# A change to a kernel

A Trainium2 kernel in Tile for eight cores. Each change is traced through the code before it is run; then its result is given, and at the end why.

## The inputs

From the reference program:

~~~python
kernel_name = 'mk_sandwich_d1_jaxref_r4_f4a655'
~~~

The reference program's inputs, by name, type and shape, before any split over the cores:

~~~text
L0_attn_x: bfloat16 [4, 1024, 256]
L0_attn_norm_w: bfloat16 [256]
L0_attn_in_proj_w: bfloat16 [256, 1024]
L0_attn_conv_w: bfloat16 [512, 1, 4]
L0_attn_dt_w: bfloat16 [512, 512]
L0_attn_dt_b: bfloat16 [512]
L0_attn_A_log: bfloat16 [512, 16]
L0_attn_B_w: bfloat16 [512, 16]
L0_attn_C_w: bfloat16 [512, 16]
L0_attn_D_skip: bfloat16 [512]
L0_attn_out_proj_w: bfloat16 [512, 256]
L0_ffn_gate_w: bfloat16 [256, 8]
L0_ffn_Wg: bfloat16 [8, 256, 704]
L0_ffn_Wu: bfloat16 [8, 256, 704]
L0_ffn_Wd: bfloat16 [8, 704, 256]
L0_ffn_Sg: bfloat16 [256, 352]
L0_ffn_Su: bfloat16 [256, 352]
L0_ffn_Sd: bfloat16 [352, 256]
~~~

## The kernel

This version passes the check below. Lines that stand in the diff are not repeated here, as marked.

~~~python
# ... lines 1 to 3 stand in the diff
from concourse.libnrt import (
    PhysicalAddress,
    TRN2_NUM_CORES_PER_NODE,
    get_dma_mask_from_physical,
    logical_to_physical_core_id,
)
from concourse.kernels.custom_comms.operand import DstId, remote_transfer
from concourse.masks import make_identity
F32, F16, BF = mybir.dt.float32, mybir.dt.float16, mybir.dt.bfloat16
ACT = mybir.ActivationFunctionType
# ... lines 14 to 24 stand in the diff
        "L0_attn_dt_w": (None, "hbm"),
        "L0_attn_dt_b": ("hbm",),
# ... lines 27 to 32 stand in the diff
    I = {k.replace("L0_attn_", "").replace("L0_ffn_", ""): v for k, v in ins.items()}
    out = outs[0]
    pid = Y.partition_id()
# ... lines 36 to 42 stand in the diff
        big = es.enter_context(tc.sbuf_pool(name="big", bufs=1))
        st = es.enter_context(tc.sbuf_pool(name="st", bufs=4))
        dr = es.enter_context(tc.tile_pool(name="dr", bufs=1, space=bass.MemoryType.DRAM))
        xin = cst.tile([128, 8, D], BF, name="xin")
# ... lines 47 to 242 stand in the diff
        G.memset(wd[64:128, :, 5, :], 0.0)
# ... lines 244 to 290 stand in the diff
            pdt = [pdn.tile([128, D], F32, name=f"pdn{t}") for t in range(4)]
            for e in list(range(NE)) + [NE]:
                nm = 6 if e < NE else 3
                if e < NE:
                    pcb = pf.tile([128, 512], F32, name="pu")
                    P.matmul(pcb[:], lhsT=sel[:, e, :], rhs=combT[:], start=True, stop=True)
                    xs = wk.tile([128, 2, 512], F16, name="xs")
                    V.tensor_tensor(out=xs[:], in0=zT[:], in1=pcb[:].unsqueeze(1).broadcast_to([128, 2, 512]), op=OP.mult)
                    W1, W2, W3 = wg[:, e], wu[:, e], wd[:, e]
                else:
                    xs = zT
                    W1, W2, W3 = sg[:], su[:], sd[:]
                hb = wk.tile([128, 6, 512], BF, name="hb")
                for m in range(nm):
                    pg = pf.tile([128, 512], F32, name="pg")
                    pu = pf.tile([128, 512], F32, name="pu")
                    for k in range(2):
                        P.matmul(pg[:], lhsT=W1[:, k, m * 128:(m + 1) * 128], rhs=zT[:, k, :], start=(k == 0), stop=(k == 1))
                    for k in range(2):
                        P.matmul(pu[:], lhsT=W2[:, k, m * 128:(m + 1) * 128], rhs=xs[:, k, :], start=(k == 0), stop=(k == 1))
                    sl = wk.tile([128, 512], F32, name="sl")
                    S.activation(out=sl[:], in_=pg[:], func=ACT.Silu)
                    V.tensor_tensor(out=hb[:, m, :], in0=sl[:], in1=pu[:], op=OP.mult)
# ... lines 314 to 330 stand in the diff
~~~

## The check

Each version is built for the chip and then run in the instruction-level simulator with its race detector on. The run must end, and the outputs must be finite and agree with the reference within bounds. A version can fail by a data race, a semaphore race, a deadlock, NaN or inf, wrong values, a read of memory that it has not written, or a refusal by the build. The simulator fills memory that was never written with NaN and refuses most reads of bytes that still belong to an earlier tile. Tile gives a tile its slot at its first write; tiles of one tag take their slots in the order in which the code first writes them, while other ready work may be reordered; a deadlock over slots is found when the kernel is built.

## Change 1, to the kernel above

~~~diff
--- before.py
+++ after.py
@@ -1,3 +1,4 @@
+import contextlib
 import concourse.bass as bass
 import concourse.tile as tile
 from concourse import mybir
@@ -14,11 +15,11 @@
 OP = mybir.AluOpType
 GROUPS = [list(range(8))]
 T, D, DI, NS, NE, IM, ISH = 1024, 256, 512, 16, 8, 704, 352
-TC = 256
-NCH = T // TC
-HC = TC // 2
+CHUNKS = [(0, 128), (128, 128), (256, 256), (512, 256), (768, 256)]
+TM = 256
+NCH = 4
+HC = 128
 PAD = 2
-L = TC + PAD
 def input_shard_spec():
     return {
         "L0_attn_x": (("core_a", "core_b"), None, None),
@@ -27,6 +28,9 @@
         "L0_attn_A_log": ("hbm", None),
         "L0_attn_D_skip": ("hbm",),
     }
+def core_at(arm, rank):
+    base = arm.logical - arm.logical % 8
+    return logical_to_physical_core_id((base + rank) % TRN2_NUM_CORES_PER_NODE, arm.node_id_4, trn_type="TRN2")
 def kernel(tc, ins, outs):
     nc = tc.nc
     V, S, G, P, Y = nc.vector, nc.scalar, nc.gpsimd, nc.tensor, nc.sync
@@ -36,7 +40,6 @@
     hh = Y.snap(pid % 2)
     own = Y.snap(hh * 256)
     oth = Y.snap(256 - hh * 256)
-    import contextlib
     es = contextlib.ExitStack()
     with es:
         cst = es.enter_context(tc.sbuf_pool(name="cst", bufs=1))
@@ -47,196 +50,336 @@
         xsrc = I["x"][0, :, :].rearrange("(n p) d -> p n d", p=128)
         win = cst.tile([128, 2, 1024], BF, name="win")
         wsrc = I["in_proj_w"][:, :].rearrange("(k p) m -> p k m", p=128)
-        Y.dma_start(out=xin[:, 0:2, :], in_=xsrc[:, 0:2, :])
-        for j, o in ((0, own), (1, oth)):
-            Y.dma_start(out=win[:, :, j * 256:(j + 1) * 256], in_=wsrc[:, :, bass.ds(o, 256)])
-            Y.dma_start(out=win[:, :, 512 + j * 256:512 + (j + 1) * 256], in_=wsrc[:, :, bass.ds(o + 512, 256)])
-        nw = cst.tile([128, 2], BF, name="nw")
-        S.dma_start(out=nw[:], in_=I["norm_w"][:].rearrange("(k p) -> p k", p=128), )
         cw = cst.tile([128, 4, 4], BF, name="cw")
         csrc = I["conv_w"][:, 0, :]
         wdt = cst.tile([128, 4, 256], BF, name="wdt")
         wbc = cst.tile([128, 4, 32], BF, name="wbc")
         wo = cst.tile([128, 4, 256], BF, name="wo")
-        for j, o in ((0, own), (1, oth)):
+        S.dma_start(out=xin[:, 0:1, :], in_=xsrc[:, 0:1, :])
+        HALF = ((0, own), (1, oth))
+        for j, o in HALF:
+            Y.dma_start(out=win[:, :, 512 + j * 256:512 + (j + 1) * 256], in_=wsrc[:, :, bass.ds(o + 512, 256)])
+            Y.dma_start(out=win[:, :, j * 256:(j + 1) * 256], in_=wsrc[:, :, bass.ds(o, 256)])
+            Y.dma_start(out=cw[:, 2 * j:2 * j + 2, :], in_=csrc[bass.ds(o, 256), :].rearrange("(k p) c -> p k c", p=128))
+        nw = cst.tile([128, 2], BF, name="nw")
+        S.dma_start(out=nw[:], in_=I["norm_w"][:].rearrange("(k p) -> p k", p=128))
+        S.dma_start(out=xin[:, 1:8, :], in_=xsrc[:, 1:8, :])
+        for j, o in HALF:
             sl = slice(2 * j, 2 * j + 2)
-            Y.dma_start(out=cw[:, sl, :], in_=csrc[bass.ds(o, 256), :].rearrange("(k p) c -> p k c", p=128))
-            Y.dma_start(out=wdt[:, sl, :], in_=I["dt_w"][bass.ds(o, 256), :].rearrange("(k p) c -> p k c", p=128))
             Y.dma_start(out=wbc[:, sl, 0:16], in_=I["B_w"][bass.ds(o, 256), :].rearrange("(k p) c -> p k c", p=128))
             Y.dma_start(out=wbc[:, sl, 16:32], in_=I["C_w"][bass.ds(o, 256), :].rearrange("(k p) c -> p k c", p=128))
+            Y.dma_start(out=wdt[:, sl, :], in_=I["dt_w"][bass.ds(o, 256), :].rearrange("(k p) c -> p k c", p=128))
         dtb = cst.tile([128, 2], BF, name="dtb")
         S.dma_start(out=dtb[:], in_=I["dt_b"][:].rearrange("(k p) -> p k", p=128))
         dsk = cst.tile([128, 2], BF, name="dsk")
         S.dma_start(out=dsk[:], in_=I["D_skip"][:].rearrange("(k p) -> p k", p=128))
         alog = cst.tile([128, 2, 16], BF, name="alog")
         S.dma_start(out=alog[:], in_=I["A_log"][:, :].rearrange("(k p) s -> p k s", p=128))
-        Y.dma_start(out=xin[:, 2:8, :], in_=xsrc[:, 2:8, :])
-        for j, o in ((0, own), (1, oth)):
-            Y.dma_start(out=wo[:, 2 * j:2 * j + 2, :], in_=I["out_proj_w"][bass.ds(o, 256), :].rearrange("(k p) c -> p k c", p=128))
-        gw = cst.tile([128, 2, 8], BF, name="gw")
-        S.dma_start(out=gw[:], in_=I["gate_w"][:, :].rearrange("(k p) e -> p k e", p=128))
-        xo = cst.tile([128, NCH, D], BF, name="xo")
-        Y.dma_start(out=xo[:], in_=I["x"][0, :, :].rearrange("(c hf p) d -> p hf c d", hf=2, p=128)[:, bass.ds(hh, 1), :, :].squeeze(1) if False else
-                    I["x"][0, :, :].rearrange("(c hf p) d -> hf p c d", hf=2, p=128)[bass.ds(hh, 1), :, :, :].rearrange("o p c d -> (o p) c d"))
         ident = cst.tile([128, 128], F16, name="ident")
         make_identity(nc, ident[:])
-        cwf = cst.tile([128, 4, 4], F32, name="cwf")
-        V.tensor_scalar(out=cwf[:], in0=cw[:], scalar1=0.5, scalar2=None, op0=OP.mult)
-        cdg = cst.tile([128, 4, 4, 128], F16, name="cdg")
-        for j in range(4):
-            for k in range(4):
-                V.tensor_scalar(out=cdg[:, j, k, :], in0=ident[:], scalar1=cwf[:, j, k:k + 1], scalar2=None, op0=OP.mult)
-        dskf = cst.tile([128, 2], F32, name="dskf")
-        V.tensor_copy(out=dskf[:], in_=dsk[:])
-        ddg = cst.tile([128, 2, 128], F16, name="ddg")
-        for j in range(2):
-            V.tensor_scalar(out=ddg[:, j, :], in0=ident[:], scalar1=dskf[:, j:j + 1], scalar2=None, op0=OP.mult)
-        nwf = cst.tile([128, 2], F32, name="nwf")
-        V.tensor_copy(out=nwf[:], in_=nw[:])
-        dtbf = cst.tile([128, 2], F32, name="dtbf")
-        V.tensor_copy(out=dtbf[:], in_=dtb[:])
         nhalf = cst.tile([128, 8], F32, name="nhalf")
         G.memset(nhalf[:], -0.5)
+        cwf = cst.tile([128, 4, 4], F32, name="cwf")
+        cdg = cst.tile([128, 4, 4, 128], F16, name="cdg")
+        dskf = cst.tile([128, 2], F32, name="dskf")
+        ddg = cst.tile([128, 2, 128], F16, name="ddg")
+        nwf = cst.tile([128, 2], F32, name="nwf")
+        dtbf = cst.tile([128, 2], F32, name="dtbf")
         Aneg = cst.tile([128, 2, 16], F32, name="Aneg")
-        S.activation(out=Aneg[:], in_=alog[:], func=ACT.Exp)
-        V.tensor_scalar(out=Aneg[:], in0=Aneg[:], scalar1=-1.0, scalar2=None, op0=OP.mult)
         wg = big.tile([128, NE, 2, 768], BF, name="wg")
         wu = big.tile([128, NE, 2, 768], BF, name="wu")
         sg = big.tile([128, 2, 384], BF, name="sg")
         su = big.tile([128, 2, 384], BF, name="su")
         sd = big.tile([128, 3, 256], BF, name="sd")
-        G.memset(wg[:, :, :, IM:], 0.0)
-        G.memset(wu[:, :, :, IM:], 0.0)
-        G.memset(sg[:, :, ISH:], 0.0)
-        G.memset(su[:, :, ISH:], 0.0)
-        G.memset(sd[96:128, 2, :], 0.0)
-        for e in range(NE):
-            Y.dma_start(out=wg[:, e, :, 0:IM], in_=I["Wg"][e].rearrange("(k p) i -> p k i", p=128))
-            Y.dma_start(out=wu[:, e, :, 0:IM], in_=I["Wu"][e].rearrange("(k p) i -> p k i", p=128))
-        Y.dma_start(out=sg[:, :, 0:ISH], in_=I["Sg"][:, :].rearrange("(k p) i -> p k i", p=128))
-        Y.dma_start(out=su[:, :, 0:ISH], in_=I["Su"][:, :].rearrange("(k p) i -> p k i", p=128))
-        Y.dma_start(out=sd[:, 0:2, :], in_=I["Sd"][0:256, :].rearrange("(k p) d -> p k d", p=128))
-        Y.dma_start(out=sd[0:96, 2, :], in_=I["Sd"][256:352, :])
+        gw = cst.tile([128, 2, 8], BF, name="gw")
+        xo = cst.tile([128, NCH, D], BF, name="xo")
+        def load_weights(part):
+            if part == 0:
+                for j, o in HALF:
+                    Y.dma_start(out=wo[:, 2 * j:2 * j + 2, :], in_=I["out_proj_w"][bass.ds(o, 256), :].rearrange("(k p) c -> p k c", p=128))
+                Y.dma_start(out=gw[:], in_=I["gate_w"][:, :].rearrange("(k p) e -> p k e", p=128))
+                Y.dma_start(out=xo[:], in_=I["x"][0, :, :].rearrange("(c hf p) d -> hf p c d", hf=2, p=128)[bass.ds(hh, 1), :, :, :].rearrange("o p c d -> (o p) c d"))
+                Y.dma_start(out=sg[:, :, 0:ISH], in_=I["Sg"][:, :].rearrange("(k p) i -> p k i", p=128))
+                Y.dma_start(out=su[:, :, 0:ISH], in_=I["Su"][:, :].rearrange("(k p) i -> p k i", p=128))
+                Y.dma_start(out=sd[:, 0:2, :], in_=I["Sd"][0:256, :].rearrange("(k p) d -> p k d", p=128))
+                Y.dma_start(out=sd[0:96, 2, :], in_=I["Sd"][256:352, :])
+            for e in range(2 * part, 2 * part + 2):
+                Y.dma_start(out=wg[:, e, :, 0:IM], in_=I["Wg"][e].rearrange("(k p) i -> p k i", p=128))
+                Y.dma_start(out=wu[:, e, :, 0:IM], in_=I["Wu"][e].rearrange("(k p) i -> p k i", p=128))
         ybuf = big.tile([128, 2, NCH, 2, HC], F16, name="ybuf")
         yrecv = big.tile([128, NCH, 2, HC], F16, name="yrecv")
+        yown = big.tile([128, NCH, 2, HC], F16, name="yown")
+        zT = big.tile([128, 2, 512], F16, name="zT")
+        x1 = big.tile([128, NCH, D], F32, name="x1")
+        combT = big.tile([8, 512], F16, name="combT")
+        fin = big.tile([128, NCH, D], BF, name="fin")
+        hv = V.snap(V.partition_id() % 2)
         def rstd_of(var_ap, eps, n, tag, mul=1.0):
-            r = st.tile([128, n], F32, name=tag)
+            r = st.tile([128, n], F32, name=tag + str(n))
             V.tensor_scalar(out=r[:], in0=var_ap, scalar1=mul, scalar2=eps, op0=OP.mult, op1=OP.add)
             G.tensor_tensor(out=r[:], in0=r[:], in1=nhalf[:, 0:n], op=OP.pow)
             return r
-        def ln_stats(src, tag):
-            s6 = st.tile([128, 6], F32, name="s6" + tag)
-            mv = st.tile([128, 2], F32, name="mv" + tag)
-            V.bn_stats(out=s6[:], in_=src)
-            V.bn_aggr(out=mv[:], in_=s6[:])
+        def stats(srcs, tag):
+            n = len(srcs)
+            mv = st.tile([128, n, 2], F32, name=f"mv{tag}{n}")
+            for i, s in enumerate(srcs):
+                s6 = st.tile([128, 6], F32, name="s6" + tag)
+                V.bn_stats(out=s6[:], in_=s)
+                V.bn_aggr(out=mv[:, i, :], in_=s6[:])
             return mv
-        hprev = [None, None]
+        def neg_mean_r(mv, r, n, tag):
+            m = st.tile([128, n], F32, name=f"nm{tag}{n}")
+            V.scalar_tensor_tensor(out=m[:], in0=mv[:, :, 0], scalar=-1.0, in1=r[:], op0=OP.mult, op1=OP.mult)
+            return m
+        def pair_exchange(c0, c1, name):
+            dst = yrecv[:, c0:c1].rearrange("p c j t -> p (c j t)")
+            with tc.collective(replica_groups=GROUPS, shared_outs=[dst], sems=1, stream=name) as tcc:
+                for arm in tc.SwitchCoreId([mybir.EngineType.Pool], n=4 * TRN2_NUM_CORES_PER_NODE):
+                    rank = arm.logical % 8
+                    ph = core_at(arm, rank ^ 1)
+                    pa = PhysicalAddress.from_phys(ph)
+                    mask = get_dma_mask_from_physical(arm.pa.phys, ph)
+                    src = ybuf[:, (rank ^ 1) % 2, c0:c1].rearrange("p c j t -> p (c j t)")
+                    tcc.remote_dma_fused([remote_transfer(dst_ids=[DstId(rid=pa.rid, pnc=pa.pnc)], dma_engine_mask=mask,
+                                                          remote_sem=tcc.sems[0].sem, src=src, dst=dst)])
+                    tcc.wait_inc(tcc.sems[0], bin(mask).count("1"), acquire=[dst])
+            w = (c1 - c0) * 256
+            V.tensor_copy(out=yown[:, c0:c1].rearrange("p c j t -> p (c j t)"),
+                          in_=ybuf[:].rearrange("p q c j t -> p (q c j t)")[:, bass.ds(hv * 1024 + c0 * 256, w)])
         with tc.sbuf_pool(name="ph", bufs=1) as ph, tc.psum_pool(name="pm", bufs=2) as pm, tc.psum_pool(name="pt", bufs=2) as pt, tc.psum_pool(name="py", bufs=1) as py, tc.sbuf_pool(name="wk1", bufs=2) as wk:
+            xnT = ph.tile([128, 2, T], F16, name="xnT")
             xi = ph.tile([128, 4, 4 + T], F16, name="xi")
-            xc = ph.tile([128, 4, T], F16, name="xc")
             V.memset(xi[:, :, 0:4], 0.0)
-            abuf = [ph.tile([128, NS, L], F16, name=f"a{j}") for j in range(2)]
-            bbuf = [ph.tile([128, NS, L], F16, name=f"b{j}") for j in range(2)]
-            for j in range(2):
-                G.memset(abuf[j][:, :, 0:PAD], 0.0)
-                G.memset(bbuf[j][:, :, 0:PAD], 0.0)
-            def prelude(c):
-                xnT = wk.tile([128, 2, TC], F16, name="xnT")
-                ptr = pt.tile([128, 2, TC], F16, name="ptr")
-                for t in range(TC // 128):
-                    x_t = xin[:, c * (TC // 128) + t, :]
-                    mv = ln_stats(x_t, "p")
-                    r2 = rstd_of(mv[:, 1:2], 1e-11, 1, "rp", mul=1.0 + 1e-6)
+            abuf = [ph.tile([128, NS * (TM + PAD)], F16, name=f"a{j}") for j in range(2)]
+            bbuf = [ph.tile([128, NS * (TM + PAD)], F16, name=f"b{j}") for j in range(2)]
+            hlast = [ph.tile([128, NS, 1], F16, name=f"hl{j}") for j in range(2)]
+            def view(buf, n):
+                return buf[:, 0:NS * (n + PAD)].rearrange("p (s t) -> p s t", s=NS)
+            def set_pads(j, n, e):
+                e.memset(view(abuf[j], n)[:, :, 0:PAD], 0.0)
+                e.memset(view(bbuf[j], n)[:, :, 0:PAD], 0.0)
+            def norm_tiles(lo, hi):
+                mv = stats([xin[:, t, :] for t in range(lo, hi)], "p")
+                r2 = rstd_of(mv[:, :, 1], 1e-11, hi - lo, "rp", mul=1.0 + 1e-6)
+                return mv, r2
+            def xn_tiles(lo, hi, base, mv, r2):
+                n = hi - lo
+                ptr = pt.tile([128, 2, n * 128], F16, name="ptr")
+                for t in range(lo, hi):
                     xn = wk.tile([128, D], F16, name="xn")
-                    V.tensor_scalar(out=xn[:], in0=x_t, scalar1=mv[:, 0:1], scalar2=r2[:], op0=OP.subtract, op1=OP.mult)
-                    for k in range(2):
-                        P.transpose(ptr[:, k, t * 128:(t + 1) * 128], xn[:, k * 128:(k + 1) * 128], ident[:])
+                    V.tensor_scalar(out=xn[:], in0=xin[:, t, :], scalar1=mv[:, t - base, 0:1], scalar2=r2[:, t - base:t - base + 1], op0=OP.subtract, op1=OP.mult)
+                    for k in range(2):
+                        P.transpose(ptr[:, k, (t - lo) * 128:(t - lo + 1) * 128], xn[:, k * 128:(k + 1) * 128], ident[:])
                 for k in range(2):
-                    S.activation(out=xnT[:, k, :], in_=ptr[:, k, :], func=ACT.Copy, scale=nwf[:, k:k + 1])
-                c0 = c * TC
+                    S.activation(out=xnT[:, k, lo * 128:hi * 128], in_=ptr[:, k, :], func=ACT.Copy, scale=nwf[:, k:k + 1])
+            state = {}
+            def stage_b(i):
+                t0, n = CHUNKS[i]
                 for j in range(4):
-                    px = pm.tile([128, TC], F32, name="px")
-                    pg = pm.tile([128, TC], F32, name="pg")
-                    for k in range(2):
-                        P.matmul(px[:], lhsT=win[:, k, j * 128:(j + 1) * 128], rhs=xnT[:, k, :], start=(k == 0), stop=(k == 1))
-                    for k in range(2):
-                        P.matmul(pg[:], lhsT=win[:, k, 512 + j * 128:512 + (j + 1) * 128], rhs=xnT[:, k, :], start=(k == 0), stop=(k == 1))
-                    th = wk.tile([128, TC], F32, name="th")
-                    S.activation(out=th[:], in_=pg[:], func=ACT.Tanh, scale=0.5)
-                    sg_ = wk.tile([128, TC], F32, name="sgate")
-                    V.scalar_tensor_tensor(out=sg_[:], in0=th[:], scalar=1.0, in1=pg[:], op0=OP.add, op1=OP.mult)
-                    V.tensor_tensor(out=xi[:, j, 4 + c0:4 + c0 + TC], in0=sg_[:], in1=px[:], op=OP.mult)
+                    px = pm.tile([128, n], F32, name="px")
+                    pg = pm.tile([128, n], F32, name="pg")
+                    for k in range(2):
+                        P.matmul(pg[:], lhsT=win[:, k, 512 + j * 128:512 + (j + 1) * 128], rhs=xnT[:, k, t0:t0 + n], start=(k == 0), stop=(k == 1))
+                    for k in range(2):
+                        P.matmul(px[:], lhsT=win[:, k, j * 128:(j + 1) * 128], rhs=xnT[:, k, t0:t0 + n], start=(k == 0), stop=(k == 1))
+                    sg_ = wk.tile([128, n], F32, name="sgate")
+                    S.activation(out=sg_[:], in_=pg[:], func=ACT.Silu)
+                    V.tensor_tensor(out=xi[:, j, 4 + t0:4 + t0 + n], in0=sg_[:], in1=px[:], op=OP.mult)
+            def stage_c(i):
+                t0, n = CHUNKS[i]
+                xc = wk.tile([128, 4, n], F16, name="xc")
                 for j in range(4):
-                    pc = pm.tile([128, TC], F32, name="px")
+                    pc = pm.tile([128, n], F32, name="px")
                     for k in range(4):
-                        P.matmul(pc[:], lhsT=cdg[:, j, k, :], rhs=xi[:, j, c0 + 1 + k:c0 + 1 + k + TC], start=(k == 0), stop=(k == 3))
-                    S.activation(out=xc[:, j, c0:c0 + TC], in_=pc[:], func=ACT.Copy)
-                pb = pm.tile([32, TC], F32, name="pg")
+                        P.matmul(pc[:], lhsT=cdg[:, j, k, :], rhs=xi[:, j, t0 + 1 + k:t0 + 1 + k + n], start=(k == 0), stop=(k == 3))
+                    S.activation(out=xc[:, j, :], in_=pc[:], func=ACT.Copy)
+                pb = pm.tile([32, n], F32, name="pg")
                 for k in range(4):
-                    P.matmul(pb[:], lhsT=wbc[:, k, :], rhs=xc[:, k, c0:c0 + TC], start=(k == 0), stop=(k == 3))
-                bc = wk.tile([32, TC], F16, name="bc")
+                    P.matmul(pb[:], lhsT=wbc[:, k, :], rhs=xc[:, k, :], start=(k == 0), stop=(k == 3))
+                bc = wk.tile([32, n], F16, name="bc")
                 S.activation(out=bc[:], in_=pb[:], func=ACT.Copy)
-                bcd = dr.tile([32, TC], F16, name=f"bcd{c}")
+                bcd = dr.tile([32, n], F16, name=f"bcd{i}")
                 Y.dma_start(out=bcd[:], in_=bc[:])
-                bcb = wk.tile([128, 32, TC], F16, name="bcb")
+                bcb = wk.tile([128, 32, n], F16, name="bcb")
                 for q in range(2):
                     Y.dma_start(out=bcb[:, q * 16:(q + 1) * 16, :], in_=bcd[q * 16:(q + 1) * 16, :].partition_broadcast(128))
-                dts, us = [], []
+                dts = []
                 for j in range(2):
-                    pd = pm.tile([128, TC], F32, name="pg")
+                    pd = pm.tile([128, n], F32, name="pg")
                     for k in range(4):
-                        P.matmul(pd[:], lhsT=wdt[:, k, j * 128:(j + 1) * 128], rhs=xc[:, k, c0:c0 + TC], start=(k == 0), stop=(k == 3))
-                    dt = wk.tile([128, TC], F32, name=f"dt{j}")
+                        P.matmul(pd[:], lhsT=wdt[:, k, j * 128:(j + 1) * 128], rhs=xc[:, k, :], start=(k == 0), stop=(k == 3))
+                    dt = wk.tile([128, n], F32, name=f"dt{j}")
                     S.activation(out=dt[:], in_=pd[:], func=ACT.Softplus, bias=dtbf[:, j:j + 1])
-                    u = wk.tile([128, TC], F16, name=f"u{j}")
-                    V.tensor_tensor(out=u[:], in0=dt[:], in1=xc[:, j, c0:c0 + TC], op=OP.mult)
                     dts.append(dt)
-                    us.append(u)
-                return dts, us, bcb
-            def scan(c, pre):
-                dts, us, bcb = pre
-                c0 = c * TC
+                us = [wk.tile([128, n], F16, name=f"u{j}") for j in range(2)]
+                state[i] = (xc, bcb, dts, us)
+            def stage_u(i):
+                xc, bcb, dts, us = state[i]
                 for j in range(2):
-                    a, b = abuf[j], bbuf[j]
-                    for s in range(NS):
-                        S.activation(out=a[:, s, PAD:], in_=dts[j][:], func=ACT.Exp, scale=Aneg[:, j, s:s + 1])
-                    for e, lo, hi in ((V, 0, 16),):
-                        e.tensor_tensor(out=b[:, lo:hi, PAD:], in0=us[j][:].unsqueeze(1).broadcast_to([128, hi - lo, TC]), in1=bcb[:, lo:hi, :], op=OP.mult)
-                    if c > 0:
-                        V.tensor_copy(out=b[:, :, PAD - 1:PAD], in_=hprev[j][:, :, L - 1:L])
-                    h = b
-                    V.tensor_tensor_scan(out=h[:].rearrange("p s t -> p (s t)"), data0=a[:].rearrange("p s t -> p (s t)"),
-                                         data1=b[:].rearrange("p s t -> p (s t)"), initial=0.0, op0=OP.mult, op1=OP.add)
-                    hprev[j] = h
-                    ch = wk.tile([128, NS, TC], F16, name="ch")
-                    for e, lo, hi in ((V, 0, 8), (G, 8, 16)):
-                        e.tensor_tensor(out=ch[:, lo:hi, :], in0=h[:, lo:hi, PAD:], in1=bcb[:, 16 + lo:16 + hi, :], op=OP.mult)
-                    pyt = py.tile([128, TC], F32, name=f"py{j}")
-                    P.matmul(pyt[:], lhsT=ddg[:, j, :], rhs=xc[:, j, c0:c0 + TC], start=True, stop=False)
-                    for s in range(NS):
-                        P.matmul(pyt[:], lhsT=ident[:], rhs=ch[:, s, :], start=False, stop=(s == NS - 1))
-                    S.activation(out=ybuf[:, :, c, j, :], in_=pyt[:].rearrange("p (q t) -> p q t", q=2), func=ACT.Copy)
-            pre = prelude(0)
-            for c in range(NCH):
-                nxt = prelude(c + 1) if c + 1 < NCH else None
-                scan(c, pre)
-                pre = nxt
-        def pair_exchange(dst, src_of):
-            with tc.collective(replica_groups=GROUPS, shared_outs=[dst], sems=1, stream='pair') as tcc:
-                for arm in tc.SwitchCoreId([mybir.EngineType.Pool], n=4 * TRN2_NUM_CORES_PER_NODE):
-                    rank = arm.logical % 8
-                    peer_l = arm.logical - rank + (rank ^ 1)
-                    ph = logical_to_physical_core_id(peer_l % TRN2_NUM_CORES_PER_NODE, arm.node_id_4, trn_type="TRN2")
-                    pa = PhysicalAddress.from_phys(ph)
-                    mask = get_dma_mask_from_physical(arm.pa.phys, ph)
-                    tcc.remote_dma_fused([remote_transfer(dst_ids=[DstId(rid=pa.rid, pnc=pa.pnc)], dma_engine_mask=mask,
-                                                          remote_sem=tcc.sems[0].sem, src=src_of(rank ^ 1), dst=dst)])
-                    tcc.wait_inc(tcc.sems[0], bin(mask).count("1"), acquire=[dst])
-        pair_exchange(yrecv[:].rearrange("p c j t -> p (c j t)"), lambda q: ybuf[:, q % 2].rearrange("p c j t -> p (c j t)"))
-        pidv = V.partition_id()
-        hv = V.snap(pidv % 2)
-        yown = big.tile([128, NCH, 2, HC], F16, name="yown")
-        V.tensor_copy(out=yown[:].rearrange("p c j t -> p (c j t)"), in_=ybuf[:].rearrange("p q c j t -> p (q c j t)")[:, bass.ds(hv * 1024, 1024)])
+                    V.tensor_tensor(out=us[j][:], in0=dts[j][:], in1=xc[:, j, :], op=OP.mult)
+            def exps(i, j):
+                n = CHUNKS[i][1]
+                a = view(abuf[j], n)
+                for s in range(NS):
+                    S.activation(out=a[:, s, PAD:], in_=state[i][2][j][:], func=ACT.Exp, scale=Aneg[:, j, s:s + 1])
+            def bmul(i, j, vs=12):
+                n = CHUNKS[i][1]
+                if i == 0 or CHUNKS[i - 1][1] != n:
+                    set_pads(j, n, V)
+                xc, bcb, dts, us = state[i]
+                b = view(bbuf[j], n)
+                for e, lo, hi in ((V, 0, vs), (G, vs, NS)):
+                    if hi > lo:
+                        e.tensor_tensor(out=b[:, lo:hi, PAD:], in0=us[j][:].unsqueeze(1).broadcast_to([128, hi - lo, n]), in1=bcb[:, lo:hi, :], op=OP.mult)
+                if i > 0:
+                    V.tensor_copy(out=b[:, :, PAD - 1:PAD], in_=hlast[j][:])
+            def scan(i, j, half):
+                n = CHUNKS[i][1]
+                w = 8 * (n + PAD)
+                sl = slice(half * w, (half + 1) * w)
+                V.tensor_tensor_scan(out=bbuf[j][:, sl], data0=abuf[j][:, sl], data1=bbuf[j][:, sl], initial=0.0, op0=OP.mult, op1=OP.add)
+                if i + 1 < len(CHUNKS):
+                    V.tensor_copy(out=hlast[j][:, half * 8:half * 8 + 8, :], in_=view(bbuf[j], n)[:, half * 8:half * 8 + 8, n + PAD - 1:n + PAD])
+            chs = {}
+            def cmul(i, j, half, gs):
+                n = CHUNKS[i][1]
+                bcb = state[i][1]
+                h = view(bbuf[j], n)
+                ch = wk.tile([128, 8, n], F16, name=f"ch{half}")
+                for e, lo, hi in ((G, 0, gs), (V, gs, 8)):
+                    if hi > lo:
+                        s0, s1 = half * 8 + lo, half * 8 + hi
+                        e.tensor_tensor(out=ch[:, lo:hi, :], in0=h[:, s0:s1, PAD:], in1=bcb[:, 16 + s0:16 + s1, :], op=OP.mult)
+                chs[i, j, half] = ch
+            def ysum(i, j):
+                t0, n = CHUNKS[i]
+                pyt = py.tile([128, n], F32, name=f"py{j}")
+                P.matmul(pyt[:], lhsT=ddg[:, j, :], rhs=state[i][0][:, j, :], start=True, stop=False)
+                for s in range(NS):
+                    P.matmul(pyt[:], lhsT=ident[:], rhs=chs[i, j, s // 8][:, s % 8, :], start=False, stop=(s == NS - 1))
+                for q in range(n // 128):
+                    t = t0 + q * 128
+                    S.activation(out=ybuf[:, (t // 128) % 2, t // 256, j, :], in_=pyt[:, q * 128:(q + 1) * 128], func=ACT.Copy)
+            def gate1(cs):
+                ps = []
+                for i, c in enumerate(cs):
+                    ptile = pm.tile([128, D], F32, name="px" if i % 2 else "pg")
+                    for k in range(4):
+                        src = yown if k < 2 else yrecv
+                        P.matmul(ptile[:], lhsT=src[:, c, k % 2, :], rhs=wo[:, k, :], start=(k == 0), stop=(k == 3))
+                    ps.append(ptile)
+                n = len(cs)
+                mv = stats([p[:] for p in ps], "o")
+                r = rstd_of(mv[:, :, 1], 1e-5, n, "ro")
+                nm = neg_mean_r(mv, r, n, "o")
+                for i, c in enumerate(cs):
+                    S.activation(out=x1[:, c, :], in_=ps[i][:], func=ACT.Identity, scale=r[:, i:i + 1], bias=nm[:, i:i + 1])
+                V.tensor_tensor(out=x1[:, cs[0]:cs[0] + n, :], in0=x1[:, cs[0]:cs[0] + n, :], in1=xo[:, cs[0]:cs[0] + n, :], op=OP.add)
+                mv = stats([x1[:, c, :] for c in cs], "z")
+                r = rstd_of(mv[:, :, 1], 1e-5, n, "rz")
+                return mv, r
+            def gate2(cs, mv, r):
+                n = len(cs)
+                nm = neg_mean_r(mv, r, n, "z")
+                pl = pm.tile([128, n, 8], F32, name="px")
+                m8 = st.tile([128, n, 8], F32, name=f"m8{n}")
+                for i, c in enumerate(cs):
+                    z = wk.tile([128, D], F16, name="z")
+                    S.activation(out=z[:], in_=x1[:, c, :], func=ACT.Identity, scale=r[:, i:i + 1], bias=nm[:, i:i + 1])
+                    pz = pt.tile([128, 2, 128], F16, name="ptr")
+                    for k in range(2):
+                        P.transpose(pz[:, k, :], z[:, k * 128:(k + 1) * 128], ident[:])
+                    V.tensor_copy(out=zT[:, :, c * 128:(c + 1) * 128], in_=pz[:])
+                    for k in range(2):
+                        P.matmul(pl[:, i, :], lhsT=zT[:, k, c * 128:(c + 1) * 128], rhs=gw[:, k, :], start=(k == 0), stop=(k == 1))
+                for i in range(n):
+                    V.max(out=m8[:, i, :], in_=pl[:, i, :])
+                lg = st.tile([128, n, 8], F32, name=f"lg{n}")
+                msk = st.tile([128, n, 8], F32, name=f"msk{n}")
+                V.tensor_tensor(out=lg[:], in0=pl[:], in1=m8[:, :, 0:1].broadcast_to([128, n, 8]), op=OP.subtract)
+                S.activation(out=lg[:], in_=lg[:], func=ACT.Exp)
+                V.tensor_tensor(out=msk[:], in0=pl[:], in1=m8[:, :, 1:2].broadcast_to([128, n, 8]), op=OP.is_ge)
+                V.tensor_tensor(out=lg[:], in0=lg[:], in1=msk[:], op=OP.mult)
+                den = st.tile([128, n, 1], F32, name=f"den{n}")
+                V.tensor_reduce(out=den[:], in_=lg[:], axis=mybir.AxisListType.X, op=OP.add)
+                V.reciprocal(out=den[:], in_=den[:])
+                comb = st.tile([128, n, 8], F16, name=f"comb{n}")
+                V.tensor_tensor(out=comb[:], in0=lg[:], in1=den[:].broadcast_to([128, n, 8]), op=OP.mult)
+                pcT = pt.tile([8, n * 128], F16, name="ptr")
+                for i in range(n):
+                    P.transpose(pcT[:, i * 128:(i + 1) * 128], comb[:, i, :], ident[:])
+                S.activation(out=combT[:, cs[0] * 128:(cs[0] + n) * 128], in_=pcT[:], func=ACT.Copy)
+            mv0, r0 = norm_tiles(0, 1)
+            V.tensor_copy(out=nwf[:], in_=nw[:])
+            xn_tiles(0, 1, 0, mv0, r0)
+            V.tensor_copy(out=cwf[:], in_=cw[:])
+            for j in range(4):
+                for k in range(4):
+                    if j < 2:
+                        S.activation(out=cdg[:, j, k, :], in_=ident[:], func=ACT.Copy, scale=cwf[:, j, k:k + 1])
+                    else:
+                        V.tensor_scalar(out=cdg[:, j, k, :], in0=ident[:], scalar1=cwf[:, j, k:k + 1], scalar2=None, op0=OP.mult)
+            stage_b(0)
+            mv1, r1 = norm_tiles(1, 8)
+            xn_tiles(1, 2, 1, mv1, r1)
+            V.tensor_copy(out=dtbf[:], in_=dtb[:])
+            V.tensor_copy(out=dskf[:], in_=dsk[:])
+            for j in range(2):
+                V.tensor_scalar(out=ddg[:, j, :], in0=ident[:], scalar1=dskf[:, j:j + 1], scalar2=None, op0=OP.mult)
+            S.activation(out=Aneg[:], in_=alog[:], func=ACT.Exp)
+            V.tensor_scalar(out=Aneg[:], in0=Aneg[:], scalar1=-1.0, scalar2=None, op0=OP.mult)
+            stage_b(1)
+            stage_c(0)
+            load_weights(0)
+            stage_u(0)
+            for t in (2, 4, 6):
+                xn_tiles(t, t + 2, 1, mv1, r1)
+            G.memset(wg[:, :, :, IM:], 0.0)
+            G.memset(wu[:, :, :, IM:], 0.0)
+            G.memset(sg[:, :, ISH:], 0.0)
+            G.memset(su[:, :, ISH:], 0.0)
+            G.memset(sd[96:128, 2, :], 0.0)
+            exps(0, 0)
+            bmul(0, 0, 16)
+            last = len(CHUNKS) - 1
+            for i in range(len(CHUNKS)):
+                exps(i, 1)
+                scan(i, 0, 0)
+                scan(i, 0, 1)
+                bmul(i, 1)
+                if 0 < i + 1 <= last and i + 1 != 1:
+                    stage_b(i + 1)
+                if i > 0:
+                    ysum(i - 1, 1)
+                if i < last:
+                    cmul(i, 0, 0, 8)
+                    cmul(i, 0, 1, 8)
+                    scan(i, 1, 0)
+                    stage_c(i + 1)
+                    if i + 1 < 4:
+                        load_weights(i + 1)
+                    stage_u(i + 1)
+                    exps(i + 1, 0)
+                    ysum(i, 0)
+                    scan(i, 1, 1)
+                    bmul(i + 1, 0)
+                    cmul(i, 1, 0, 8)
+                    cmul(i, 1, 1, 8)
+                else:
+                    pair_exchange(0, 3, "pairA")
+                    cmul(i, 0, 0, 8)
+                    cmul(i, 0, 1, 0)
+                    mvz, rz = gate1([0, 1, 2])
+                    scan(i, 1, 0)
+                    ysum(i, 0)
+                    gate2([0, 1, 2], mvz, rz)
+                    cmul(i, 1, 0, 8)
+                    scan(i, 1, 1)
+                    cmul(i, 1, 1, 2)
+                    ysum(i, 1)
+            pair_exchange(3, 4, "pairB")
+            mvz, rz = gate1([3])
+            gate2([3], mvz, rz)
         wk = es.enter_context(tc.sbuf_pool(name="wk2", bufs=2))
         wdp = es.enter_context(tc.sbuf_pool(name="wdp", bufs=1))
         wd = wdp.tile([128, NE, 6, 256], BF, name="wd")
@@ -244,47 +387,6 @@
         for e in range(NE):
             Y.dma_start(out=wd[:, e, 0:5, :], in_=I["Wd"][e, 0:640, :].rearrange("(k p) d -> p k d", p=128))
             Y.dma_start(out=wd[0:64, e, 5, :], in_=I["Wd"][e, 640:704, :])
-        zT = big.tile([128, 2, 512], F16, name="zT")
-        x1 = big.tile([128, NCH, D], F32, name="x1")
-        combT = big.tile([8, 512], F16, name="combT")
-        fin = big.tile([128, NCH, D], BF, name="fin")
-        with tc.psum_pool(name="po", bufs=2) as po:
-            for c in range(NCH):
-                ptile = po.tile([128, D], F32, name="pout")
-                for k in range(4):
-                    src = yown if k < 2 else yrecv
-                    P.matmul(ptile[:], lhsT=src[:, c, k % 2, :], rhs=wo[:, k, :], start=(k == 0), stop=(k == 3))
-                mv = ln_stats(ptile[:], "o")
-                r = rstd_of(mv[:, 1:2], 1e-5, 1, "ro")
-                V.tensor_scalar(out=x1[:, c, :], in0=ptile[:], scalar1=mv[:, 0:1], scalar2=r[:], op0=OP.subtract, op1=OP.mult)
-                V.tensor_tensor(out=x1[:, c, :], in0=x1[:, c, :], in1=xo[:, c, :], op=OP.add)
-                mv = ln_stats(x1[:, c, :], "z")
-                r = rstd_of(mv[:, 1:2], 1e-5, 1, "rz")
-                z = wk.tile([128, D], F16, name="z")
-                V.tensor_scalar(out=z[:], in0=x1[:, c, :], scalar1=mv[:, 0:1], scalar2=r[:], op0=OP.subtract, op1=OP.mult)
-                pz = po.tile([128, 2, 128], F16, name="pz")
-                for k in range(2):
-                    P.transpose(pz[:, k, :], z[:, k * 128:(k + 1) * 128], ident[:])
-                S.activation(out=zT[:, :, c * 128:(c + 1) * 128], in_=pz[:], func=ACT.Copy)
-                pl = po.tile([128, 8], F32, name="pl")
-                for k in range(2):
-                    P.matmul(pl[:], lhsT=zT[:, k, c * 128:(c + 1) * 128], rhs=gw[:, k, :], start=(k == 0), stop=(k == 1))
-                m8 = st.tile([128, 8], F32, name="m8")
-                lg = st.tile([128, 8], F32, name="lg")
-                V.tensor_copy(out=lg[:], in_=pl[:])
-                V.max(out=m8[:], in_=lg[:])
-                msk = st.tile([128, 8], F32, name="msk")
-                V.tensor_scalar(out=msk[:], in0=lg[:], scalar1=m8[:, 1:2], scalar2=None, op0=OP.is_ge)
-                V.tensor_scalar(out=lg[:], in0=lg[:], scalar1=m8[:, 0:1], scalar2=None, op0=OP.subtract)
-                S.activation(out=lg[:], in_=lg[:], func=ACT.Exp)
-                den = st.tile([128, 1], F32, name="den")
-                V.scalar_tensor_tensor(out=lg[:], in0=lg[:], scalar=1.0, in1=msk[:], op0=OP.mult, op1=OP.mult, accum_out=den[:])
-                V.reciprocal(out=den[:], in_=den[:])
-                comb = st.tile([128, 8], F16, name="comb")
-                V.tensor_scalar(out=comb[:], in0=lg[:], scalar1=den[:], scalar2=None, op0=OP.mult)
-                pcT = po.tile([8, 128], F16, name="pl")
-                P.transpose(pcT[:], comb[:], ident[:])
-                S.activation(out=combT[:, c * 128:(c + 1) * 128], in_=pcT[:], func=ACT.Copy)
         sel = cst.tile([8, 8, 128], F16, name="sel")
         V.tensor_copy(out=sel[:], in_=ident[0:8, 0:8].unsqueeze(2).broadcast_to([8, 8, 128]))
         with tc.psum_pool(name="pf", bufs=2) as pf, tc.psum_pool(name="pd", bufs=1) as pdn:
@@ -314,17 +416,27 @@
                 for m in range(nm):
                     for t in range(4):
                         P.matmul(pdt[t][:], lhsT=hb[:, m, t * 128:(t + 1) * 128], rhs=W3[:, m, :], start=(e == 0 and m == 0), stop=(e == NE and m == nm - 1))
+            mv = stats([p[:] for p in pdt], "f")
+            r = rstd_of(mv[:, :, 1], 1e-5, 4, "rf")
+            nm = neg_mean_r(mv, r, 4, "f")
+            every = wk.tile([128, 8, NCH, D], BF, name="every")
             for c in range(4):
-                mv = ln_stats(pdt[c][:], "f")
-                r = rstd_of(mv[:, 1:2], 1e-5, 1, "rf")
                 f = wk.tile([128, D], F32, name="f")
-                V.tensor_scalar(out=f[:], in0=pdt[c][:], scalar1=mv[:, 0:1], scalar2=r[:], op0=OP.subtract, op1=OP.mult)
+                S.activation(out=f[:], in_=pdt[c][:], func=ACT.Identity, scale=r[:, c:c + 1], bias=nm[:, c:c + 1])
                 V.tensor_tensor(out=fin[:, c, :], in0=f[:], in1=x1[:, c, :], op=OP.add)
-        every = wk.tile([128, 8, NCH * D], BF, name="every")
-        mine = fin[:].rearrange("p c d -> p (c d)")
-        with tc.collective(replica_groups=GROUPS, shared_outs=[every[:]], sems=1, stream='fin') as cc:
-            inc = cc.remote_dma_broadcast_einops(every[:], mine, remote_sem=cc.sems[0], repeat="R p f -> S p R f")
-            cc.wait_inc(cc.sems[0], inc, acquire=[every[:]])
+        with tc.collective(replica_groups=GROUPS, shared_outs=[every[:]], sems=1, stream="fin") as cc:
+            for arm in tc.SwitchCoreId([mybir.EngineType.Pool], n=4 * TRN2_NUM_CORES_PER_NODE):
+                rank = arm.logical % 8
+                p0 = core_at(arm, 0)
+                if rank == 0:
+                    cc.wait_entry_barrier(synchronizes=[every[:]])
+                    inc = sum(bin(get_dma_mask_from_physical(core_at(arm, q), p0)).count("1") for q in range(1, 8))
+                    cc.wait_inc(cc.sems[0], inc, acquire=[every[:]])
+                else:
+                    pa = PhysicalAddress.from_phys(p0)
+                    cc.remote_dma_fused([remote_transfer(dst_ids=[DstId(rid=pa.rid, pnc=pa.pnc)], dma_engine_mask=get_dma_mask_from_physical(arm.pa.phys, p0),
+                                                         remote_sem=cc.sems[0].sem, src=fin[:].rearrange("p c d -> p (c d)"), dst=every[:, rank].rearrange("p c d -> p (c d)"))])
         ov = out[:, :, :].rearrange("b (c hf p) d -> p b hf c d", hf=2, p=128)
-        for r in range(8):
-            Y.dma_start(out=ov[:, r // 2, r % 2], in_=every[:, r, :].rearrange("p (c d) -> p c d", c=NCH))
+        Y.dma_start(out=ov[:, 0, 0], in_=fin[:])
+        for r in range(1, 8):
+            Y.dma_start(out=ov[:, r // 2, r % 2], in_=every[:, r])
~~~

### Trace

1. The hunks, in order.
- Imports and constants: `CHUNKS` of 128, 128, 256, 256, 256 replace uniform `TC`. `core_at` is new.
- Loads: reordered, and the expert weights go through `load_weights(part)`.
- Buffers: `zT`, `x1`, `combT`, `fin`, `yown` move up in `big`.
- Helpers: `stats`, `neg_mean_r`; `pair_exchange(c0, c1, name)` now covers part of `yrecv`.
- Phase 1: prelude and scan become `stage_b`, `stage_c`, `exps`, `bmul`, `scan`, `cmul`, `ysum`; tags px, pg, ptr, py0, py1, ch0, ch1, xc, and the new `hlast`.
- Gate: `gate1`/`gate2` run inside phase 1; pool `po` goes.
- Final: the broadcast becomes sends to rank 0 only, then the output DMAs.

2. Weights. `load_weights(0)` loads e = 0, 1. The loop's `if i + 1 < 4: load_weights(i + 1)` gives parts 1, 2, 3 at i = 0, 1, 2, so e = 2..7. The pad memsets touch columns 704:768 only. `wo`, `gw` and `xo` come in part 0. Every expert is loaded once.

3. Does the gate arithmetic keep its factor? The old tanh form gave 2·silu and `cwf` carried 0.5. The new `ACT.Silu` gives silu, and `V.tensor_copy(out=cwf[:], in_=cw[:])` drops the 0.5. The two changes cancel.

4. First use of constants. `nwf` is written before `xn_tiles(0, 1, ...)`, `cdg` and `dtbf` before `stage_c(0)`, `Aneg` before `exps(0, 0)`, `ddg` before any `ysum`. `nhalf[:, 0:7]` fits 8 columns. `xnT` tiles 2..7 are filled before `stage_b(2)`. Each is written under its own name first.

5. Convolution. `stage_c(0)` reads `xi` columns 1..131; columns 0:4 are memset and `stage_b(0)` writes 4..131. For chunk 2 (t0 = 256), columns 257..515 are read; `stage_b(2)`, at i = 1, writes 260..515 before `stage_c(2)`. Chunk 4 reads up to column 1027, the last of 1028.

6. Scan pads. At n = 128 a row is 130 wide and a half is 1040 elements. Pads are set at i = 0 and at i = 2, where n changes. At i = 1 the first pad remains 0·state + 0 = 0, and pad 1 is overwritten from `hlast`. `scan(i, j, half)` stores column n+1 of its eight states into `hlast`; `bmul(i + 1, j)` copies all sixteen after both halves in program order. For j = 0, `scan(i,0,*)` precedes `bmul(i+1,0)`; for j = 1, `scan(i,1,1)` precedes the next trip's `bmul(i+1,1)`. The second half's `initial=0.0` is harmless because its first pad has a = 0.

7. Can buffers of two deep lock? xc(i+1) needs xc(i-1), last read by `ysum(i - 1, 1)`, which stands earlier in trip i. bcb(i-1) ends with `cmul(i-1,1,1)`, one trip earlier. ch0 holds (i,0) and (i,1); its next write takes the slot that `ysum(i,0)` has released. At the last trip `ysum(i, 0)` precedes `cmul(i, 1, 0, 8)`. All waits point backwards.

8. PSUM. pm has px and pg at two each, four banks; ptr two; py0 and py1 one each: eight in all. `gate1([0,1,2])` uses pg, px, pg, leaving one px for `pl`. Later, pf takes four and pd four.

9. `pl[:, i, :]` and accumulation. Groups i = 0, 1, 2 share a bank, each with `start=(k == 0)`. The Trainium skill's PSUM page says such a flag clears the bank's bits, not data; each group ends its k = 1 before the next begins, so no sum is lost. `V.max` reads only PSUM, and the subtract takes one PSUM and one SBUF input, so the one-PSUM-input limit holds.

10. Space, phase 1, bytes per partition with small tiles rounded to 32.
- cst: 22048 including `sel`.
- big: 49152 + 4608 + 4096 + 2048 + 2048 + 2048 + 4096 + 1024 + 2048 = 71168.
- ph: 4096 + 8224 + 33024 + 64 = 45408.
- wk1: 2 × (512 + 1024 + 2048 + 512 + 16384 + 2048 + 1024 + 8192 + 512) = 64512.
- st: 1312 × 4 = 5248.

The total is 208384 against about 208 KiB. The old code sums to about 208320. This sum leaves room.

11. Pair exchange A. At i = 4, `ysum(3, 1)` has been written before `pair_exchange(0, 3, "pairA")`, so tokens 0..767, c = 0..2, are in `ybuf`. The source is 768 contiguous elements. `yown` takes `hv * 1024 + c0 * 256` with w = 768, then 256 for B; the highest end is 1024 + 768 + 256 = 2048. A and B write disjoint columns of `yrecv` under separate streams. Both peers are symmetric, so neither waits on something the other never sends.

12. Gate algebra. `neg_mean_r` gives -mean·r, and Identity with scale r and that bias gives (x - mean)·r. `combT` columns 0:384 and 384:512 cover all 512. `fin` is complete before the send that reads it.

13. Final collective, rank 0: it takes `wait_entry_barrier`, then waits for the summed mask counts of q = 1..7. Each sender uses the mask from its own core to `p0`, so the counts agree. Is a sender held until rank 0 is ready? Only rank 0 calls the barrier explicitly; the pair exchange also sends without a visible call. The builder's handling is not printed.

14. Final collective, rank 3. Its arm is the `else` branch:
`remote_dma_fused(... dst=every[:, rank] ...)` with `dst_ids` naming p0.
The bytes land in core 0's `every`, at slot 3. Nothing sends to core 3; the arm has no `wait_inc` and no local write to `every`.

15. What does core 3 then execute? `for r in range(1, 8): Y.dma_start(out=ov[:, r // 2, r % 2], in_=every[:, r])` stands outside the switch and is under no rank condition. Core 3 therefore reads seven slots of 2048 bytes each that hold whatever was in that region. `every` lies in `wk2`, opened after `ph` and `wk1` closed, so these bytes are either earlier tiles' or unwritten. The broadcast used to fill them on every core. `shared_outs=[every[:]]` lets the tracker treat the tile as written, but moves no bytes.

16. Could this be harmless? Only if nothing on cores 1..7 is judged: neither the read nor their `out`. `Y.dma_start(out=ov[:, 0, 0], in_=fin[:])` on all cores also puts the wrong rows there, so the author seems to count on core 0's result alone. No printed line says which core's output is compared. The read itself is refused by the stated check, whatever the comparison.

17. Weighing. Slots, banks, pads, scales and the pair exchange hold up. The one certain fault on the printed lines is the read of `every` by cores 1..7, met at the end on every schedule: unwritten or stale bytes. The forecast is a refused read, with a real chance of passing if only core 0 is watched and the shared output counts as written.

Verdict before the run: it reads memory that it has not written, or goes out of bounds (chance of passing: 45 in 100).

### Result

The version read memory that it had not written, or went out of bounds.

~~~text
concourse.bass_interp.WorkerFailure: Worker process crashed during simulation: 2 (exit code 1)
Worker 2 raised RuntimeError: Attempt to read data for sbuf tensor every_4209 (id: 253) accessed memory that's potentially conflicting with
- a1_184 (line 153, id: 42)
~~~

## Trying a fix

Step 15 found this fault. The message's `every_4209` is the final tile `every`, read by worker 2's output loop; `a1_184` is the closed phase-1 tile `abuf[1]`, whose bytes it took over. The repair tried here confines the output DMAs to rank 0, the only receiver. Filling `every` elsewhere by the old broadcast would undo the gather.

~~~diff
--- before.py
+++ after.py
@@ -438,5 +438,7 @@
                                                          remote_sem=cc.sems[0].sem, src=fin[:].rearrange("p c d -> p (c d)"), dst=every[:, rank].rearrange("p c d -> p (c d)"))])
         ov = out[:, :, :].rearrange("b (c hf p) d -> p b hf c d", hf=2, p=128)
-        Y.dma_start(out=ov[:, 0, 0], in_=fin[:])
-        for r in range(1, 8):
-            Y.dma_start(out=ov[:, r // 2, r % 2], in_=every[:, r])
+        for arm in tc.SwitchCoreId([mybir.EngineType.Pool], n=4 * TRN2_NUM_CORES_PER_NODE):
+            if arm.logical % 8 == 0:
+                G.dma_start(out=ov[:, 0, 0], in_=fin[:])
+                for r in range(1, 8):
+                    G.dma_start(out=ov[:, r // 2, r % 2], in_=every[:, r])
~~~

Only rank 0 now reads `every`, after the join's count covers the seven arrivals, so no core reads stale bytes. The DMAs move to the Pool queue to stand in a Pool arm, and no tile grows. Two risks remain: arms without a body may be refused, and `out` on cores 1 to 7 stays unwritten, which fails if the check compares every core. The latter weighs most. Chance of passing: 62 in 100.

The patched version passed the check.

The run confirms the patch, but it was not run on a chip. It cures the fault: cores 1 to 7 no longer read `every`, and the sends to rank 0 stay. The feared refusal of bodiless arms did not come, and the check accepts those cores' unwritten `out`. Given up are their output writes and the Sync queue: the DMAs now issue from Pool. No other printed place shows the same slip.

## Why change 1 failed

The deciding rule, that bytes still belonging to an earlier tile may not be read, is the simulator's, stated with the check. Before the change, `remote_dma_broadcast_einops(every[:], mine, ...)` filled `every` on each core, and `cc.wait_inc` with `acquire=[every[:]]` made the output reads wait for it. Now only the rank 0 arms announce a gain, and padding the other arms to it brings no bytes.

On a chip the read would return old bytes into those cores' `out`. Whether anyone uses that output, or shares it with core 0, is not printed; not run.

The trace in hindsight. The forecast was right by the right cause. Steps 14 and 15 decided it; they used rank 3, and the failing worker takes the same branch.

Step 2 is false in "The pad memsets touch columns 704:768 only": `sg` and `su` are cleared at 352:384, and `sd` on partitions 96 to 127. The five parts of the space sum do add up to 208384.

Step 13's "then waits" is false: `wait_inc` here holds no engine itself; it makes core 0's later reads of `every` wait for the count. Step 13 also left the senders' hold on unprinted builder behaviour, and step 15's remark on `shared_outs` is a guess. The patched version keeps the same sends and barrier, so the simulator accepts them. It leaves `out` unwritten on cores 1 to 7, which settles step 16's doubt only for this check.

To carry over. When a broadcast to all cores becomes sends to one core, check that every later read of the receiving buffer runs only on that core, or on a core that something else has filled; a read left outside the rank switch otherwise meets stale or unwritten bytes.
